# A change to a kernel

A Trainium2 kernel in Tile for eight cores. Each change is traced through the code before it is run; then its result is given, and at the end why.

## The inputs

From the reference program:

~~~python
kernel_name = 'mk_recurrent_d1_jaxref_r4_b4a310'
~~~

The reference program's inputs, by name, type and shape, before any split over the cores:

~~~text
L0_attn_x: bfloat16 [8, 512, 512]
L0_attn_Wq: bfloat16 [512, 512]
L0_attn_Wk: bfloat16 [512, 512]
L0_attn_Wv: bfloat16 [512, 512]
L0_attn_Wo: bfloat16 [512, 512]
L0_ffn_w_fc: bfloat16 [2048, 512]
L0_ffn_w_proj: bfloat16 [512, 2048]
~~~

## The kernel

This version passes the check below.

~~~python
import math
import ml_dtypes
import numpy as np
from concourse import mybir
from concourse.libnrt import PhysicalAddress, get_dma_mask_from_physical, logical_to_physical_core_id
BF = mybir.dt.bfloat16
F32 = mybir.dt.float32
ALU = mybir.AluOpType
ACTF = mybir.ActivationFunctionType
AX = mybir.AxisListType
CORES = ("core_a", "core_b", "hbm")
def input_shard_spec():
    return {
        "L0_attn_x": (CORES, None, None),
        "L0_attn_Wv": (CORES, None),
        "L0_attn_Wo": (CORES, None),
        "L0_ffn_w_fc": (CORES, None),
        "L0_ffn_w_proj": (None, CORES),
    }
def _consts():
    p = np.arange(128)
    t = np.arange(512)
    j = (p % 32) // 2
    inv = np.exp(-math.log(10000.0) * (2.0 * j) / 32.0)
    ang = t[None, :] * inv[:, None]
    rot = np.zeros((128, 128), np.float32)
    for k in range(0, 128, 2):
        rot[k + 1, k] = -1.0
        rot[k, k + 1] = 1.0
    table = np.concatenate([np.cos(ang), np.sin(ang), rot], axis=1)
    return np.eye(128).astype(ml_dtypes.bfloat16), table.astype(ml_dtypes.bfloat16)
def kernel(tc, ins, outs):
    nc = tc.nc
    out = outs[0]
    S = 512
    ET = mybir.EngineType
    x_d = ins["L0_attn_x"][:, :, :].rearrange("b (t p) d -> p (b t) d", p=128)
    w_d = [ins["L0_attn_W" + n][:, :].rearrange("(o p) i -> p o i", p=128) for n in "qk"]
    fc_d = ins["L0_ffn_w_fc"][:, :].rearrange("(o p) i -> p o i", p=128)
    pj_d = ins["L0_ffn_w_proj"][:, :].rearrange("(o p) f -> p o f", p=128)
    id_np, table_np = _consts()
    id_d = nc.inline_tensor(id_np, name="identity")
    cst_d = nc.inline_tensor(table_np, name="rope_table")
    with (
        tc.sbuf_pool(name="big", bufs=1) as big,
        tc.sbuf_pool(name="work", bufs=2) as work,
        tc.sbuf_pool(name="pp", bufs=4) as pp,
        tc.psum_pool(name="ps_s", bufs=2) as ps_s,
        tc.psum_pool(name="ps_mm", bufs=1) as ps_mm,
        tc.psum_pool(name="ps_av", bufs=2) as ps_av,
    ):
        ident = big.tile([128, 128], BF, name="ident")
        x_sb = big.tile([128, 4, S], BF, name="x_sb")
        w_sb = [big.tile([128, 4, 512], BF, name="w_sb%d" % i) for i in range(2)]
        vo_sb = big.tile([128, 512], BF, name="vo_sb")
        allVO = big.tile([128, 8, 4, 128], BF, name="allVO")
        fc_sb = big.tile([128, 2, 512], BF, name="fc_sb")
        pj_sb = big.tile([128, 4, 256], BF, name="pj_sb")
        cst = big.tile([128, 1152], BF, name="cst")
        cos = cst[:, 0:512]
        sin = cst[:, 512:1024]
        rot = cst[:, 1024:1152]
        part_all = big.tile([128, 8, 2], F32, name="part_all")
        allF = big.tile([128, 8, 1024], BF, name="allF")
        allP = big.tile([128, 8, 1028], BF, name="allP")
        ev = [big.tile([128, 8, 512], BF, name="ev%d" % i) for i in range(3)]
        evh = [big.tile([128, 8, 256], BF, name="evh%d" % i) for i in range(2)]
        nc.scalar.preload_act_table_set("gelu_and_others")
        nc.sync.dma_start(out=ident[:], in_=id_d[:, :])
        for tt in range(4):
            nc.sync.dma_start(out=x_sb[:, tt, :], in_=x_d[:, tt, :])
        nc.sync.dma_start(out=w_sb[0][:], in_=w_d[0])
        nc.sync.dma_start(out=fc_sb[:], in_=fc_d)
        nc.sync.dma_start(out=pj_sb[:], in_=pj_d)
        nc.sync.dma_start(out=vo_sb[0:64, :], in_=ins["L0_attn_Wv"][:, :])
        nc.sync.dma_start(out=vo_sb[64:128, :], in_=ins["L0_attn_Wo"][:, :])
        nc.sync.dma_start(out=w_sb[1][:], in_=w_d[1])
        nc.sync.dma_start(out=cst[:], in_=cst_d[:, :])
        for e in evh:
            nc.vector.memset(e[:], 0.0)
        zero = big.tile([128, 128], BF, name="zero")
        nc.gpsimd.memset(zero[:], 0.0)
        mhalf = big.tile([128, 4], F32, name="mhalf")
        nc.gpsimd.memset(mhalf[:], -0.5)
        ones_f = big.tile([128, 128], F32, name="ones_f")
        nc.gpsimd.memset(ones_f[:], 1.0)
        ones_b = big.tile([128, 128], BF, name="ones_b")
        nc.gpsimd.memset(ones_b[:], 1.0)
        v_sb = big.tile([128, 4, 16, 33], BF, name="v_sb")
        nc.gpsimd.memset(v_sb[:, :, :, 32:33], 1.0)
        with (
            tc.collective(
                replica_groups=[list(range(8))],
                shared_outs=[part_all[:], allVO[:], allF[:], allP[:]] + [e[:] for e in ev + evh],
                sems=9,
            ) as cc,
            tc.manual_schedule(engines={ET.PE, ET.Activation, ET.DVE, ET.Pool}),
        ):
            sems = cc.sems
            def gather(k, dst, src):
                inc = cc.remote_dma_broadcast_einops(dst, src, remote_sem=sems[k], repeat="R p f -> S p R f")
                cc.wait_inc(sems[k], inc, acquire=[dst])
            stats = big.tile([128, 4, 6], F32, name="stats")
            mv = big.tile([128, 4, 2], F32, name="mv")
            ve2 = big.tile([128, 4], F32, name="ve2")
            rstd2 = big.tile([128, 4], F32, name="rstd2")
            ve1 = big.tile([128, 4], F32, name="ve1")
            rstd1 = big.tile([128, 4], F32, name="rstd1")
            cfac = big.tile([128, 4], F32, name="cfac")
            xf = big.tile([128, 4, S], BF, name="xf")
            xfT = big.tile([128, 4, S], BF, name="xfT")
            wTq = big.tile([128, 4, 512], BF, name="wTq")
            wTk = big.tile([128, 4, 512], BF, name="wTk")
            def ln_stats(tt):
                nc.vector.bn_stats(stats[:, tt, :], x_sb[:, tt, :])
                nc.vector.bn_aggr(mv[:, tt, :], stats[:, tt, :])
                nc.vector.tensor_scalar(ve2[:, tt : tt + 1], mv[:, tt, 1:2], 1.0 + 1e-6, 1e-11, ALU.mult, ALU.add)
                nc.gpsimd.tensor_tensor(rstd2[:, tt : tt + 1], ve2[:, tt : tt + 1], mhalf[:, tt : tt + 1], ALU.pow)
            nmr = big.tile([128, 4], F32, name="nmr")
            def ln_apply(tt, eng):
                if eng == "a":
                    col = slice(tt, tt + 1)
                    nc.gpsimd.tensor_tensor(nmr[:, col], mv[:, tt, 0:1], rstd2[:, col], ALU.mult)
                    nc.gpsimd.tensor_scalar(nmr[:, col], nmr[:, col], -1.0, None, ALU.mult)
                    nc.scalar.activation(xf[:, tt, :], x_sb[:, tt, :], ACTF.Identity, bias=nmr[:, col], scale=rstd2[:, col])
                    return
                nc.vector.tensor_scalar(xf[:, tt, :], x_sb[:, tt, :], mv[:, tt, 0:1], rstd2[:, tt : tt + 1], ALU.subtract, ALU.mult)
            def xf_transpose(tt):
                pt = ps_av.tile([128, 4, 128], BF, name="av")
                for ic in range(4):
                    nc.tensor.transpose(pt[:, ic, :], xf[:, tt, ic * 128 : (ic + 1) * 128], ident[:])
                return pt
            def w_transpose(src, half):
                pt = ps_mm.tile([128, 4, 256], BF, name="m%d" % half)
                for o in range(2):
                    for ic in range(4):
                        nc.tensor.transpose(pt[:, ic, o * 128 : (o + 1) * 128], src[:, half * 2 + o, ic * 128 : (ic + 1) * 128], ident[:])
                return pt
            def tok(tt):
                return slice(tt * 128, (tt + 1) * 128)
            warm = ps_s.tile([128, 2, 512], F32, name="s")
            for _ in range(36):
                nc.tensor.matmul(warm[:, 0, 0:128], zero[:], zero[:], start=True, stop=True)
            ln_stats(0)
            ln_stats(1)
            ln_apply(0, "a")
            ln_stats(2)
            ln_apply(1, "a")
            ln_stats(3)
            ln_apply(2, "v")
            ln_apply(3, "v")
            nc.gpsimd.tensor_scalar(ve1[:], mv[:, :, 1], 1e-5, None, ALU.add)
            nc.gpsimd.tensor_tensor(rstd1[:], ve1[:], mhalf[:], ALU.pow)
            nc.gpsimd.tensor_tensor(cfac[:], ve2[:], rstd2[:], ALU.mult)
            nc.gpsimd.tensor_tensor(cfac[:], cfac[:], rstd1[:], ALU.mult)
            xp = [xf_transpose(0)]
            nc.vector.tensor_copy(xfT[:, :, tok(0)], xp[0][:])
            wqp = [w_transpose(w_sb[0], 0)]
            nc.scalar.copy(wTq[:, :, 0:256], wqp[0][:])
            for tt in (1, 2, 3):
                xp.append(xf_transpose(tt))
                nc.vector.tensor_copy(xfT[:, :, tok(tt)], xp[tt][:])
            vop = ps_av.tile([128, 4, 128], BF, name="av")
            for ic in range(4):
                nc.tensor.transpose(vop[:, ic, :], vo_sb[:, ic * 128 : (ic + 1) * 128], ident[:])
            mineVO = big.tile([128, 512], BF, name="mineVO")
            nc.scalar.copy(mineVO[:], vop[:].rearrange("p a b -> p (a b)"))
            gather(7, allVO[:].rearrange("p r a b -> p r (a b)"), mineVO[:])
            part = big.tile([128, 2], F32, name="part")
            scr = work.tile([128, 1024], BF, name="scr")
            nc.scalar.activation(scr[:], fc_sb[:].rearrange("p a b -> p (a b)"), ACTF.Abs, accum_out=part[:, 0:1])
            scr = work.tile([128, 1024], BF, name="scr")
            nc.scalar.activation(scr[:], pj_sb[:].rearrange("p a b -> p (a b)"), ACTF.Abs, accum_out=part[:, 1:2])
            qkT = big.tile([128, 2, 4, S], BF, name="qkT")
            def qk(w, c0):
                ps = ps_s.tile([128, 2, 512], F32, name="s")
                wT = (wTq, wTk)[w]
                for k in range(2):
                    c = c0 + k
                    for ic in range(4):
                        nc.tensor.matmul(ps[:, k, :], wT[:, ic, c * 128 : (c + 1) * 128], xfT[:, ic, :], start=ic == 0, stop=ic == 3)
                raw = work.tile([128, 2, 512], BF, name="raw", bufs=3)
                nc.scalar.copy(raw[:], ps[:])
                return raw
            wqp.append(w_transpose(w_sb[0], 1))
            nc.vector.tensor_copy(wTq[:, :, 256:512], wqp[1][:])
            raw_q0 = qk(0, 0)
            pt = ps_av.tile([128, 512], F32, name="av")
            nc.tensor.matmul(pt[:, 0:2], ones_f[:], part[:], start=True, stop=True)
            partm = big.tile([128, 2], F32, name="partm")
            nc.vector.tensor_copy(partm[:], pt[:, 0:2])
            gather(0, part_all[:], partm[:])
            def diagonals(eng, col, n):
                dgs = []
                for k in range(n):
                    dg = work.tile([128, 128], F32, name="dg%d" % k, bufs=1)
                    eng.tensor_scalar(dg[:], ident[:], col[:, k : k + 1], None, ALU.mult)
                    dgs.append(dg)
                return dgs
            def row_broadcast(ps, dgs):
                for k, dg in enumerate(dgs):
                    nc.tensor.matmul(ps[:, k * 128 : (k + 1) * 128], ones_f[:], dg[:], start=True, stop=True)
            dgs = diagonals(nc.vector, cfac, 4)
            rawT = ps_s.tile([128, 2, 1024], BF, name="s")
            for fo in range(2):
                for ic in range(4):
                    nc.tensor.transpose(rawT[:, 0, ic * 256 + fo * 128 : ic * 256 + fo * 128 + 128], fc_sb[:, fo, ic * 128 : (ic + 1) * 128], ident[:])
            for fo in range(2):
                for oc in range(4):
                    nc.tensor.transpose(rawT[:, 1, fo * 512 + oc * 128 : fo * 512 + (oc + 1) * 128], pj_sb[:, oc, fo * 128 : (fo + 1) * 128], ident[:])
            fpT = big.tile([128, 2, 1024], BF, name="fpT")
            nc.scalar.copy(fpT[:, 0, :], rawT[:, 0, :])
            nc.vector.tensor_copy(fpT[:, 1, :], rawT[:, 1, :])
            cb = ps_av.tile([128, 512], F32, name="av")
            row_broadcast(cb, dgs)
            cosc = big.tile([128, 512], BF, name="cosc")
            sinc = big.tile([128, 512], BF, name="sinc")
            nc.vector.tensor_tensor(cosc[:], cb[:], cos, ALU.mult)
            nc.vector.tensor_tensor(sinc[:], cb[:], sin, ALU.mult)
            wkp = [w_transpose(w_sb[1], 0)]
            nc.scalar.copy(wTk[:, :, 0:256], wkp[0][:])
            raw_q1 = qk(0, 2)
            wkp.append(w_transpose(w_sb[1], 1))
            nc.vector.tensor_copy(wTk[:, :, 256:512], wkp[1][:])
            def rope(w, c0, raw):
                qc = work.tile([128, 2, 512], BF, name="qc")
                qs = work.tile([128, 2, 512], BF, name="qs")
                for k in range(2):
                    nc.gpsimd.tensor_tensor(qc[:, k, :], raw[:, k, :], cosc[:], ALU.mult)
                    ps = ps_av.tile([128, 512], F32, name="av")
                    nc.tensor.matmul(ps[:], rot, raw[:, k, :], start=True, stop=True)
                    nc.vector.tensor_tensor(qs[:, k, :], ps[:], sinc[:], ALU.mult)
                nc.vector.tensor_tensor(qkT[:, w, c0 : c0 + 2, :], qc[:], qs[:], ALU.add)
            tot = big.tile([128, 2], F32, name="tot")
            gam = big.tile([128, 2], F32, name="gam")
            thr = big.tile([128, 2], F32, name="thr")
            nthr = big.tile([128, 2], F32, name="nthr")
            mineF = big.tile([128, 1024], BF, name="mineF")
            mineP = big.tile([128, 1028], BF, name="mineP")
            def thresholds():
                nc.vector.tensor_reduce(tot[:], part_all[:].rearrange("p r f -> p f r"), AX.X, ALU.add)
                nc.vector.tensor_scalar(nthr[:], tot[:], -0.5 / 1048576.0, -0.5e-6, ALU.mult, ALU.add)
                nc.vector.tensor_scalar(thr[:], tot[:], 0.5 / 1048576.0, 0.5e-6, ALU.mult, ALU.add)
                nc.vector.tensor_scalar(gam[:], tot[:], 1.0 / 1048576.0, None, ALU.mult)
            def ternary(t, k):
                neg = work.tile([128, 1024], BF, name="scr")
                pos = work.tile([128, 1024], BF, name="scr")
                nc.vector.tensor_scalar(neg[:], fpT[:, k, :], nthr[:, k : k + 1], None, ALU.is_lt)
                nc.vector.tensor_scalar(pos[:], fpT[:, k, :], thr[:, k : k + 1], None, ALU.is_gt)
                nc.vector.tensor_tensor(t, pos[:], neg[:], ALU.subtract)
            def values_of(tt):
                ps = ps_mm.tile([128, 512], F32, name="m%d" % (tt % 2))
                for ic in range(4):
                    nc.tensor.matmul(ps[:], xfT[:, ic, tok(tt)], allVO[:, :, ic, 0:64], start=ic == 0, stop=ic == 3)
                nc.scalar.activation(v_sb[:, tt, :, 0:32], ps[:].rearrange("p (h d) -> p h d", h=16), ACTF.Copy, scale=cfac[:, tt : tt + 1])
            raw_k0 = qk(1, 0)
            thresholds()
            ternary(mineF[:], 0)
            gather(1, allF[:], mineF[:])
            rope(0, 0, raw_q0)
            raw_k1 = qk(1, 2)
            rope(0, 2, raw_q1)
            ternary(mineP[:, 0:1024], 1)
            values_of(0)
            rc = ps_av.tile([128, 4], F32, name="av")
            values_of(1)
            for oc in range(4):
                for fo in range(2):
                    o = fo * 512 + oc * 128
                    nc.tensor.matmul(rc[:, oc : oc + 1], mineP[:, o : o + 128], ones_b[:, 0:1], start=fo == 0, stop=fo == 1)
            nc.vector.tensor_copy(mineP[:, 1024:1028], rc[:])
            gather(2, allP[:], mineP[:])
            rope(1, 0, raw_k0)
            values_of(2)
            values_of(3)
            rope(1, 2, raw_k1)
            hT = big.tile([128, 16, S], BF, name="hT")
            st_ps = ps_av.tile([128, 2, 4], F32, name="av")
            nc.tensor.matmul(st_ps[:].rearrange("p a b -> p (a b)"), zero[:], zero[:, 0:8], start=True, stop=False, skip_group_check=True)
            sums = {}
            def up(r):
                ps = ps_s.tile([128, 2, 512], F32, name="s")
                for fo in range(2):
                    for ic in range(4):
                        o = ic * 256 + fo * 128
                        nc.tensor.matmul(ps[:, fo, :], allF[:, r, o : o + 128], xfT[:, ic, :], start=ic == 0, stop=ic == 3)
                h = hT[:, 2 * r : 2 * r + 2, :]
                nc.scalar.activation(h, ps[:], ACTF.Gelu, scale=gam[:, 0:1])
                h1 = work.tile([128, S], BF, name="h1")
                nc.gpsimd.tensor_tensor(h1[:], hT[:, 2 * r, :], hT[:, 2 * r + 1, :], ALU.add)
                sq = work.tile([128, 2, S], BF, name="sq")
                nc.vector.tensor_tensor(sq[:], h, h, ALU.mult)
                h2 = work.tile([128, S], BF, name="h2")
                nc.vector.tensor_tensor(h2[:], sq[:, 0, :], sq[:, 1, :], ALU.add)
                sums[r] = (h1, h2)
            def hidden_stats(r):
                for k, h in enumerate(sums.pop(r)):
                    for tt in range(4):
                        nc.tensor.matmul(st_ps[:, k, tt : tt + 1], h[:, tok(tt)], ones_b[:, 0:1], start=False, stop=r == 7, skip_group_check=True)
            rs = big.tile([128, 512], F32, name="rs")
            for r in range(8):
                up(r)
                if r >= 2:
                    hidden_stats(r - 2)
                if r == 5:
                    rcs = big.tile([128, 4], F32, name="rcs")
                    nc.vector.tensor_reduce(rcs[:], allP[:, :, 1024:1028].rearrange("p r f -> p f r"), AX.X, ALU.add)
                    dgs = diagonals(nc.vector, rcs, 4)
                if r == 7:
                    rb = ps_mm.tile([128, 512], F32, name="m1")
                    row_broadcast(rb, dgs)
                    nc.vector.tensor_copy(rs[:], rb[:])
            nc.scalar.preload_act_table_set("exp_and_others")
            inv_sqrt = 1.0 / math.sqrt(32.0)
            group = {0: 4, 1: 2, 2: 1, 3: 1}
            units = [(qt, c0, group[qt]) for qt in range(4) for c0 in range(0, 4, group[qt])]
            recs = [big.tile([128, nh, 4, 1], F32, name="rec%d" % u) for u, (_, _, nh) in enumerate(units)]
            pes = {}
            gates = {}
            ctxs = {}
            ctxTs = {}
            pos = {}
            nm = big.tile([128, 4], F32, name="nm")
            hs = big.tile([128, 4], F32, name="hs")
            def scores(u):
                qt, c0, nh = units[u]
                n = qt + 1
                ps = [ps_s.tile([128, 2, 512], F32, name="s") for _ in range(2)]
                for ci in range(nh):
                    for kc in range(n):
                        for j in range(4):
                            o = (ci * n + kc) * 128
                            nc.tensor.matmul(
                                ps[j // 2][:, j % 2, o : o + 128],
                                qkT[j * 32 : j * 32 + 32, 1, c0 + ci, tok(kc)],
                                qkT[j * 32 : j * 32 + 32, 0, c0 + ci, tok(qt)],
                                start=True,
                                stop=True,
                            )
                for half in range(2):
                    pe = pp.tile([128, 2, nh, n, 128], BF, name="pe")
                    nc.scalar.activation(
                        pe[:].rearrange("p b c k q -> p b (c k q)"), ps[half][:, :, 0 : nh * n * 128], ACTF.Exp, scale=inv_sqrt
                    )
                    nc.gpsimd.affine_select(
                        pe[:, :, :, qt, :], pe[:, :, :, qt, :],
                        pattern=[[0, 2], [0, nh], [1, 128]], compare_op=ALU.is_ge, fill=0.0, base=0, channel_multiplier=-1,
                    )
                    pes[u, half] = pe
            def values(u, part):
                qt, c0, nh = units[u]
                n = qt + 1
                nc2 = min(nh, 2)
                av = ps_av.tile([128, nc2, 4, 33], F32, name="av")
                for j in range(4):
                    pe = pes[u, j // 2]
                    for ci in range(nc2):
                        h = (c0 + part * 2 + ci) * 4 + j
                        for kc in range(n):
                            nc.tensor.matmul(av[:, ci, j, :], pe[:, j % 2, part * 2 + ci, kc, :], v_sb[:, kc, h, :], start=kc == 0, stop=kc == n - 1)
                ctx = work.tile([128, nc2, 4, 32], BF, name="ctx")
                rec = recs[u][:, part * 2 : part * 2 + nc2]
                nc.vector.reciprocal(rec, av[:, :, :, 32:33])
                nc.vector.tensor_tensor(ctx[:], av[:, :, :, 0:32], rec.to_broadcast([128, nc2, 4, 32]), ALU.mult)
                ctxs[u, part] = ctx
            def flip(u, part):
                nc2 = min(units[u][2], 2)
                ctx = ctxs.pop((u, part))
                ct = ps_av.tile([128, nc2, 128], BF, name="av")
                for ci in range(nc2):
                    nc.tensor.transpose(ct[:, ci, :], ctx[:, ci].rearrange("p a b -> p (a b)"), ident[:])
                ctxT = work.tile([128, nc2, 128], BF, name="ctxT", bufs=3)
                nc.vector.tensor_copy(ctxT[:], ct[:])
                ctxTs[u, part] = ctxT
            def wo(u, part):
                qt, c0, nh = units[u]
                nc2 = min(nh, 2)
                ctxT = ctxTs.pop((u, part))
                for ci in range(nc2):
                    c = c0 + part * 2 + ci
                    if c == 0:
                        pos[qt] = ps_mm.tile([128, 512], F32, name="m1")
                    po = pos[qt]
                    if qt == 3 and c == 3:
                        for k in range(2):
                            nc.tensor.matmul(po[:, k * 256 : k * 256 + 256], ctxT[:, ci, :], allVO[:, k * 4 : k * 4 + 4, c, 64:128], start=False, stop=True, skip_group_check=True)
                            finish_half(k)
                    else:
                        nc.tensor.matmul(po[:], ctxT[:, ci, :], allVO[:, :, c, 64:128], start=c == 0, stop=c == 3, skip_group_check=True)
                        if c == 3:
                            finish(qt)
            def gate(qt):
                th, hu = gates[qt]
                g = work.tile([128, 512], BF, name="g", bufs=2)
                nc.vector.scalar_tensor_tensor(g[:], th[:], 1.0, hu[:], ALU.add, ALU.mult)
                gates[qt] = g
            def finish(qt):
                sg = work.tile([128, 512], BF, name="sg")
                nc.vector.tensor_tensor(sg[:], pos[qt][:], gates[qt][:], ALU.mult)
                y = work.tile([128, 512], BF, name="y")
                nc.vector.tensor_tensor(y[:], sg[:], x_sb[:, qt, :], ALU.add)
                gather(3 + qt, ev[qt][:], y[:])
                nc.sync.dma_start(out=out[:, tok(qt), :].rearrange("r p d -> p r d"), in_=ev[qt][:])
            def finish_half(k):
                cols = slice(k * 256, k * 256 + 256)
                sg = work.tile([128, 256], BF, name="sgh")
                nc.vector.tensor_tensor(sg[:], pos[3][:, cols], gates[3][:, cols], ALU.mult)
                y = work.tile([128, 256], BF, name="yh")
                nc.vector.tensor_tensor(y[:], sg[:], x_sb[:, 3, cols], ALU.add)
                sem = sems[(6, 8)[k]]
                for arm in tc.SwitchCoreId([ET.Pool], n=512):
                    node, base = arm.pa.node_id, arm.logical - arm.logical % 8
                    to, masks = PhysicalAddress.from_phys(logical_to_physical_core_id(base, node, trn_type="TRN2")), []
                    for r in range(8):
                        masks.append(get_dma_mask_from_physical(logical_to_physical_core_id(base + r, node, trn_type="TRN2"), to.phys))
                    me = arm.logical % 8
                    cc.remote_dma(evh[k][:, me, :], y[:], remote_sem=sem, pid=to.pnc, routing_id=to.rid, dma_engine_mask=masks[me])
                    if me == 0:
                        cc.wait_inc(sem, sum(bin(m).count("1") for m in masks), acquire=[evh[k][:]])
                nc.sync.dma_start(out=out[:, tok(3), cols].rearrange("r p d -> p r d"), in_=evh[k][:])
            def norm_factors():
                hm = big.tile([128, 2, 4], F32, name="hm")
                nc.vector.tensor_scalar(hm[:], st_ps[:], 1.0 / 2048.0, None, ALU.mult)
                nc.vector.tensor_scalar(nm[:], hm[:, 0, :], -1.0, None, ALU.mult)
                hv = big.tile([128, 4], F32, name="hv")
                nc.vector.tensor_tensor(hv[:], hm[:, 0, :], hm[:, 0, :], ALU.mult)
                nc.vector.tensor_tensor(hv[:], hm[:, 1, :], hv[:], ALU.subtract)
                nc.vector.tensor_scalar(hv[:], hv[:], 0.0, 1e-6, ALU.max, ALU.add)
                nc.gpsimd.tensor_tensor(hs[:], hv[:], mhalf[:], ALU.pow)
                nc.vector.tensor_scalar(hs[:], hs[:], gam[:, 1:2], 0.5, ALU.mult, ALU.mult)
            def down(qt):
                ps = ps_mm.tile([128, 512], F32, name="m0")
                for c in range(16):
                    nc.tensor.matmul(ps[:], hT[:, c, tok(qt)], allP[:, c // 2, (c % 2) * 512 : (c % 2) * 512 + 512], start=c == 0, stop=c == 15)
                    if c < 15:
                        yield
                u = work.tile([128, 512], F32, name="u")
                nc.vector.scalar_tensor_tensor(u[:], rs[:], nm[:, qt : qt + 1], ps[:], ALU.mult, ALU.add)
                th = work.tile([128, 512], F32, name="th")
                nc.scalar.activation(th[:], u[:], ACTF.Tanh, scale=hs[:, qt : qt + 1])
                hu = work.tile([128, 512], BF, name="hu")
                nc.vector.tensor_scalar(hu[:], u[:], hs[:, qt : qt + 1], None, ALU.mult)
                gates[qt] = (th, hu)
                yield
            steps = [gen for qt in range(4) for gen in [down(qt)] * 16]
            progress = [0]
            def fill(k):
                for _ in range(min(k, len(steps))):
                    next(steps.pop(0))
                    progress[0] += 1
            gated = [0]
            def gate_ready():
                while gated[0] < 4 and progress[0] >= 16 * (gated[0] + 1) + 2:
                    gate(gated[0])
                    gated[0] += 1
            hidden_stats(6)
            fill(5)
            scores(0)
            hidden_stats(7)
            norm_factors()
            fill(11)
            plan = {0: (2, 3, 2), 1: (2, 3, 0), 2: (2, 3, 0)}
            ready = []
            for u in range(len(units)):
                qt, c0, nh = units[u]
                a, b, c = plan.get(u, (2, 3, 0))
                if u + 1 < len(units):
                    scores(u + 1)
                gate_ready()
                for it in ready:
                    wo(*it)
                ready = []
                fill(a)
                for part in range((nh + 1) // 2):
                    values(u, part)
                    fill(b)
                    flip(u, part)
                    ready.append((u, part))
                fill(c)
            fill(64)
            while gated[0] < 4:
                gate(gated[0])
                gated[0] += 1
            for it in ready:
                wo(*it)
~~~

## The check

Each version is built for the chip and then run in the instruction-level simulator with its race detector on. The run must end, and the outputs must be finite and agree with the reference within bounds. A version can fail by a data race, a semaphore race, a deadlock, NaN or inf, wrong values, a read of memory that it has not written, or a refusal by the build. The simulator fills memory that was never written with NaN and refuses most reads of bytes that still belong to an earlier tile. Tile gives a tile its slot at its first write; tiles of one tag take their slots in the order in which the code first writes them, while other ready work may be reordered; a deadlock over slots is found when the kernel is built.

## Change 1, to the kernel above

~~~diff
--- before.py
+++ after.py
@@ -113,17 +113,12 @@
             wTk = big.tile([128, 4, 512], BF, name="wTk")
             def ln_stats(tt):
                 nc.vector.bn_stats(stats[:, tt, :], x_sb[:, tt, :])
+            def ln_moments(tt):
                 nc.vector.bn_aggr(mv[:, tt, :], stats[:, tt, :])
-                nc.vector.tensor_scalar(ve2[:, tt : tt + 1], mv[:, tt, 1:2], 1.0 + 1e-6, 1e-11, ALU.mult, ALU.add)
-                nc.gpsimd.tensor_tensor(rstd2[:, tt : tt + 1], ve2[:, tt : tt + 1], mhalf[:, tt : tt + 1], ALU.pow)
-            nmr = big.tile([128, 4], F32, name="nmr")
-            def ln_apply(tt, eng):
-                if eng == "a":
-                    col = slice(tt, tt + 1)
-                    nc.gpsimd.tensor_tensor(nmr[:, col], mv[:, tt, 0:1], rstd2[:, col], ALU.mult)
-                    nc.gpsimd.tensor_scalar(nmr[:, col], nmr[:, col], -1.0, None, ALU.mult)
-                    nc.scalar.activation(xf[:, tt, :], x_sb[:, tt, :], ACTF.Identity, bias=nmr[:, col], scale=rstd2[:, col])
-                    return
+            def ln_scale(a, b):
+                nc.vector.tensor_scalar(ve2[:, a:b], mv[:, a:b, 1], 1.0 + 1e-6, 1e-11, ALU.mult, ALU.add)
+                nc.gpsimd.tensor_tensor(rstd2[:, a:b], ve2[:, a:b], mhalf[:, a:b], ALU.pow)
+            def ln_apply(tt):
                 nc.vector.tensor_scalar(xf[:, tt, :], x_sb[:, tt, :], mv[:, tt, 0:1], rstd2[:, tt : tt + 1], ALU.subtract, ALU.mult)
             def xf_transpose(tt):
                 pt = ps_av.tile([128, 4, 128], BF, name="av")
@@ -138,28 +133,47 @@
                 return pt
             def tok(tt):
                 return slice(tt * 128, (tt + 1) * 128)
+            def diagonals(eng, col, n):
+                dgs = []
+                for k in range(n):
+                    dg = work.tile([128, 128], F32, name="dg%d" % k, bufs=1)
+                    eng.tensor_scalar(dg[:], ident[:], col[:, k : k + 1], None, ALU.mult)
+                    dgs.append(dg)
+                return dgs
+            def row_broadcast(ps, dgs):
+                for k, dg in enumerate(dgs):
+                    nc.tensor.matmul(ps[:, k * 128 : (k + 1) * 128], ones_f[:], dg[:], start=True, stop=True)
             warm = ps_s.tile([128, 2, 512], F32, name="s")
-            for _ in range(36):
+            for _ in range(64):
                 nc.tensor.matmul(warm[:, 0, 0:128], zero[:], zero[:], start=True, stop=True)
             ln_stats(0)
             ln_stats(1)
-            ln_apply(0, "a")
+            ln_moments(0)
+            ln_moments(1)
             ln_stats(2)
-            ln_apply(1, "a")
+            ln_scale(0, 2)
             ln_stats(3)
-            ln_apply(2, "v")
-            ln_apply(3, "v")
+            ln_moments(2)
+            ln_moments(3)
+            ln_apply(0)
+            ln_scale(2, 4)
+            ln_apply(1)
+            ln_apply(2)
+            ln_apply(3)
             nc.gpsimd.tensor_scalar(ve1[:], mv[:, :, 1], 1e-5, None, ALU.add)
             nc.gpsimd.tensor_tensor(rstd1[:], ve1[:], mhalf[:], ALU.pow)
             nc.gpsimd.tensor_tensor(cfac[:], ve2[:], rstd2[:], ALU.mult)
             nc.gpsimd.tensor_tensor(cfac[:], cfac[:], rstd1[:], ALU.mult)
-            xp = [xf_transpose(0)]
-            nc.vector.tensor_copy(xfT[:, :, tok(0)], xp[0][:])
             wqp = [w_transpose(w_sb[0], 0)]
             nc.scalar.copy(wTq[:, :, 0:256], wqp[0][:])
-            for tt in (1, 2, 3):
+            xp = []
+            for tt in range(4):
                 xp.append(xf_transpose(tt))
-                nc.vector.tensor_copy(xfT[:, :, tok(tt)], xp[tt][:])
+                if tt % 2:
+                    nc.vector.tensor_copy(xfT[:, :, tok(tt)], xp[tt][:])
+                else:
+                    nc.scalar.copy(xfT[:, :, tok(tt)], xp[tt][:])
+            dgs = diagonals(nc.vector, cfac, 4)
             vop = ps_av.tile([128, 4, 128], BF, name="av")
             for ic in range(4):
                 nc.tensor.transpose(vop[:, ic, :], vo_sb[:, ic * 128 : (ic + 1) * 128], ident[:])
@@ -190,17 +204,6 @@
             partm = big.tile([128, 2], F32, name="partm")
             nc.vector.tensor_copy(partm[:], pt[:, 0:2])
             gather(0, part_all[:], partm[:])
-            def diagonals(eng, col, n):
-                dgs = []
-                for k in range(n):
-                    dg = work.tile([128, 128], F32, name="dg%d" % k, bufs=1)
-                    eng.tensor_scalar(dg[:], ident[:], col[:, k : k + 1], None, ALU.mult)
-                    dgs.append(dg)
-                return dgs
-            def row_broadcast(ps, dgs):
-                for k, dg in enumerate(dgs):
-                    nc.tensor.matmul(ps[:, k * 128 : (k + 1) * 128], ones_f[:], dg[:], start=True, stop=True)
-            dgs = diagonals(nc.vector, cfac, 4)
             rawT = ps_s.tile([128, 2, 1024], BF, name="s")
             for fo in range(2):
                 for ic in range(4):
@@ -222,11 +225,14 @@
             raw_q1 = qk(0, 2)
             wkp.append(w_transpose(w_sb[1], 1))
             nc.vector.tensor_copy(wTk[:, :, 256:512], wkp[1][:])
-            def rope(w, c0, raw):
+            def rope_cos(raw):
                 qc = work.tile([128, 2, 512], BF, name="qc")
+                for k in range(2):
+                    nc.gpsimd.tensor_tensor(qc[:, k, :], raw[:, k, :], cosc[:], ALU.mult)
+                return qc
+            def rope_sin(w, c0, raw, qc):
                 qs = work.tile([128, 2, 512], BF, name="qs")
                 for k in range(2):
-                    nc.gpsimd.tensor_tensor(qc[:, k, :], raw[:, k, :], cosc[:], ALU.mult)
                     ps = ps_av.tile([128, 512], F32, name="av")
                     nc.tensor.matmul(ps[:], rot, raw[:, k, :], start=True, stop=True)
                     nc.vector.tensor_tensor(qs[:, k, :], ps[:], sinc[:], ALU.mult)
@@ -253,30 +259,24 @@
                 for ic in range(4):
                     nc.tensor.matmul(ps[:], xfT[:, ic, tok(tt)], allVO[:, :, ic, 0:64], start=ic == 0, stop=ic == 3)
                 nc.scalar.activation(v_sb[:, tt, :, 0:32], ps[:].rearrange("p (h d) -> p h d", h=16), ACTF.Copy, scale=cfac[:, tt : tt + 1])
+            qc_q0 = rope_cos(raw_q0)
+            thresholds()
             raw_k0 = qk(1, 0)
-            thresholds()
             ternary(mineF[:], 0)
             gather(1, allF[:], mineF[:])
-            rope(0, 0, raw_q0)
+            qc_q1 = rope_cos(raw_q1)
+            rope_sin(0, 0, raw_q0, qc_q0)
             raw_k1 = qk(1, 2)
-            rope(0, 2, raw_q1)
-            ternary(mineP[:, 0:1024], 1)
+            qc_k0 = rope_cos(raw_k0)
+            rope_sin(0, 2, raw_q1, qc_q1)
             values_of(0)
-            rc = ps_av.tile([128, 4], F32, name="av")
             values_of(1)
-            for oc in range(4):
-                for fo in range(2):
-                    o = fo * 512 + oc * 128
-                    nc.tensor.matmul(rc[:, oc : oc + 1], mineP[:, o : o + 128], ones_b[:, 0:1], start=fo == 0, stop=fo == 1)
-            nc.vector.tensor_copy(mineP[:, 1024:1028], rc[:])
-            gather(2, allP[:], mineP[:])
-            rope(1, 0, raw_k0)
+            qc_k1 = rope_cos(raw_k1)
+            rope_sin(1, 0, raw_k0, qc_k0)
             values_of(2)
             values_of(3)
-            rope(1, 2, raw_k1)
+            ternary(mineP[:, 0:1024], 1)
             hT = big.tile([128, 16, S], BF, name="hT")
-            st_ps = ps_av.tile([128, 2, 4], F32, name="av")
-            nc.tensor.matmul(st_ps[:].rearrange("p a b -> p (a b)"), zero[:], zero[:, 0:8], start=True, stop=False, skip_group_check=True)
             sums = {}
             def up(r):
                 ps = ps_s.tile([128, 2, 512], F32, name="s")
@@ -300,9 +300,20 @@
             rs = big.tile([128, 512], F32, name="rs")
             for r in range(8):
                 up(r)
+                if r == 0:
+                    rope_sin(1, 2, raw_k1, qc_k1)
+                    rc = ps_mm.tile([128, 4], F32, name="m0")
+                    for oc in range(4):
+                        for fo in range(2):
+                            o = fo * 512 + oc * 128
+                            nc.tensor.matmul(rc[:, oc : oc + 1], mineP[:, o : o + 128], ones_b[:, 0:1], start=fo == 0, stop=fo == 1)
+                    nc.vector.tensor_copy(mineP[:, 1024:1028], rc[:])
+                    gather(2, allP[:], mineP[:])
+                    st_ps = ps_av.tile([128, 2, 4], F32, name="av")
+                    nc.tensor.matmul(st_ps[:].rearrange("p a b -> p (a b)"), zero[:], zero[:, 0:8], start=True, stop=False, skip_group_check=True)
                 if r >= 2:
                     hidden_stats(r - 2)
-                if r == 5:
+                if r == 6:
                     rcs = big.tile([128, 4], F32, name="rcs")
                     nc.vector.tensor_reduce(rcs[:], allP[:, :, 1024:1028].rearrange("p r f -> p f r"), AX.X, ALU.add)
                     dgs = diagonals(nc.vector, rcs, 4)
@@ -401,33 +412,37 @@
                 nc.vector.tensor_tensor(y[:], sg[:], x_sb[:, qt, :], ALU.add)
                 gather(3 + qt, ev[qt][:], y[:])
                 nc.sync.dma_start(out=out[:, tok(qt), :].rearrange("r p d -> p r d"), in_=ev[qt][:])
+            yh = {}
             def finish_half(k):
                 cols = slice(k * 256, k * 256 + 256)
                 sg = work.tile([128, 256], BF, name="sgh")
                 nc.vector.tensor_tensor(sg[:], pos[3][:, cols], gates[3][:, cols], ALU.mult)
-                y = work.tile([128, 256], BF, name="yh")
-                nc.vector.tensor_tensor(y[:], sg[:], x_sb[:, 3, cols], ALU.add)
-                sem = sems[(6, 8)[k]]
+                yh[k] = work.tile([128, 256], BF, name="yh")
+                nc.vector.tensor_tensor(yh[k][:], sg[:], x_sb[:, 3, cols], ALU.add)
+            def send_last():
+                pair = (sems[6], sems[8])
                 for arm in tc.SwitchCoreId([ET.Pool], n=512):
                     node, base = arm.pa.node_id, arm.logical - arm.logical % 8
-                    to, masks = PhysicalAddress.from_phys(logical_to_physical_core_id(base, node, trn_type="TRN2")), []
-                    for r in range(8):
-                        masks.append(get_dma_mask_from_physical(logical_to_physical_core_id(base + r, node, trn_type="TRN2"), to.phys))
-                    me = arm.logical % 8
-                    cc.remote_dma(evh[k][:, me, :], y[:], remote_sem=sem, pid=to.pnc, routing_id=to.rid, dma_engine_mask=masks[me])
+                    cores = [logical_to_physical_core_id(base + r, node, trn_type="TRN2") for r in range(8)]
+                    masks = [get_dma_mask_from_physical(c, cores[0]) for c in cores]
+                    to, me = PhysicalAddress.from_phys(cores[0]), arm.logical % 8
+                    for k in range(2):
+                        cc.remote_dma(evh[k][:, me, :], yh[k][:], remote_sem=pair[k], pid=to.pnc, routing_id=to.rid, dma_engine_mask=masks[me])
                     if me == 0:
-                        cc.wait_inc(sem, sum(bin(m).count("1") for m in masks), acquire=[evh[k][:]])
-                nc.sync.dma_start(out=out[:, tok(3), cols].rearrange("r p d -> p r d"), in_=evh[k][:])
-            def norm_factors():
-                hm = big.tile([128, 2, 4], F32, name="hm")
-                nc.vector.tensor_scalar(hm[:], st_ps[:], 1.0 / 2048.0, None, ALU.mult)
-                nc.vector.tensor_scalar(nm[:], hm[:, 0, :], -1.0, None, ALU.mult)
+                        for k in range(2):
+                            cc.wait_inc(pair[k], sum(bin(m).count("1") for m in masks), acquire=[evh[k][:]])
+                for k in range(2):
+                    nc.sync.dma_start(out=out[:, tok(3), k * 256 : k * 256 + 256].rearrange("r p d -> p r d"), in_=evh[k][:])
+            def norm_mean():
+                nc.vector.tensor_scalar(nm[:], st_ps[:, 0, :], -1.0 / 2048.0, None, ALU.mult)
+            def norm_scale():
                 hv = big.tile([128, 4], F32, name="hv")
-                nc.vector.tensor_tensor(hv[:], hm[:, 0, :], hm[:, 0, :], ALU.mult)
-                nc.vector.tensor_tensor(hv[:], hm[:, 1, :], hv[:], ALU.subtract)
+                hq = big.tile([128, 4], F32, name="hq")
+                nc.vector.tensor_scalar(hv[:], st_ps[:, 1, :], 1.0 / 2048.0, None, ALU.mult)
+                nc.vector.tensor_tensor(hq[:], nm[:], nm[:], ALU.mult)
+                nc.vector.tensor_tensor(hv[:], hv[:], hq[:], ALU.subtract)
                 nc.vector.tensor_scalar(hv[:], hv[:], 0.0, 1e-6, ALU.max, ALU.add)
                 nc.gpsimd.tensor_tensor(hs[:], hv[:], mhalf[:], ALU.pow)
-                nc.vector.tensor_scalar(hs[:], hs[:], gam[:, 1:2], 0.5, ALU.mult, ALU.mult)
             def down(qt):
                 ps = ps_mm.tile([128, 512], F32, name="m0")
                 for c in range(16):
@@ -436,6 +451,8 @@
                         yield
                 u = work.tile([128, 512], F32, name="u")
                 nc.vector.scalar_tensor_tensor(u[:], rs[:], nm[:, qt : qt + 1], ps[:], ALU.mult, ALU.add)
+                if qt == 0:
+                    nc.vector.tensor_scalar(hs[:], hs[:], gam[:, 1:2], 0.5, ALU.mult, ALU.mult)
                 th = work.tile([128, 512], F32, name="th")
                 nc.scalar.activation(th[:], u[:], ACTF.Tanh, scale=hs[:, qt : qt + 1])
                 hu = work.tile([128, 512], BF, name="hu")
@@ -450,36 +467,39 @@
                     progress[0] += 1
             gated = [0]
             def gate_ready():
-                while gated[0] < 4 and progress[0] >= 16 * (gated[0] + 1) + 2:
+                while gated[0] < 4 and (progress[0] >= 16 * (gated[0] + 1) + 2 or not steps):
                     gate(gated[0])
                     gated[0] += 1
             hidden_stats(6)
             fill(5)
             scores(0)
             hidden_stats(7)
-            norm_factors()
+            norm_mean()
+            norm_scale()
             fill(11)
-            plan = {0: (2, 3, 2), 1: (2, 3, 0), 2: (2, 3, 0)}
+            last = len(units) - 1
             ready = []
-            for u in range(len(units)):
-                qt, c0, nh = units[u]
-                a, b, c = plan.get(u, (2, 3, 0))
-                if u + 1 < len(units):
-                    scores(u + 1)
-                gate_ready()
+            def flip_ready():
+                for it in ready:
+                    flip(*it)
+            def wo_ready():
                 for it in ready:
                     wo(*it)
-                ready = []
-                fill(a)
+                ready.clear()
+            for u, (qt, c0, nh) in enumerate(units):
+                if u < last:
+                    scores(u + 1)
+                flip_ready()
+                gate_ready()
+                fill(2)
                 for part in range((nh + 1) // 2):
                     values(u, part)
-                    fill(b)
-                    flip(u, part)
+                    if part == 0:
+                        wo_ready()
+                    fill(2 + (u < 6))
+                for part in range((nh + 1) // 2):
                     ready.append((u, part))
-                fill(c)
-            fill(64)
-            while gated[0] < 4:
-                gate(gated[0])
-                gated[0] += 1
-            for it in ready:
-                wo(*it)
+            flip_ready()
+            gate_ready()
+            wo_ready()
+            send_last()
~~~

### Trace

1. Hunks in order.
 - LN split into `ln_stats`, `ln_moments`, `ln_scale(a, b)`, `ln_apply`. `nmr` and the ScalarE form go. Touches `mv`, `ve2`, `rstd2`, `xf`.
 - `diagonals` and `row_broadcast` are defined earlier; warm-up goes from 36 to 64 matmuls; the weight transpose precedes the x transposes; `xfT` copies alternate ScalarE/VectorE; `dgs` is built earlier (tags dg0..dg3, bufs=1).
 - `rope` splits into `rope_cos` (Pool, tag qc) and `rope_sin` (tags av, qs).
 - `ternary(mineP)`, `rc` (now tag m0), `gather(2)`, `st_ps` and the last `rope_sin` move. `rcs` moves from r=5 to r=6.
 - `finish_half` only computes; `send_last` sends both halves under one switch (sems 6 and 8).
 - `norm_factors` becomes `norm_mean` and `norm_scale`; the `gam` multiply moves into `down(0)`.
 - The unit loop is rewritten: flips come one unit later, `wo` after the first values part.

2. LN. `ln_scale(0, 2)` reads `mv[:, 0:2, 1]`, a [128,2] view with step 2, after `ln_moments(0)` and `(1)`. `ln_scale(2, 4)` follows moments 2 and 3. Each `ln_apply(tt)` follows the scale of its range, with `ln_apply(1)` covered by the first call. `cfac` reads all of `ve2` and `rstd2` after both calls. Pool's pow operands are SBUF only. No column of `ve2` or `rstd2` is read unwritten, and no `nmr` reader remains.

3. Transposes. `w_transpose(w_sb[0], 0)` fills m0: 4*256*2 = 2048 bytes, one bank. The four x transposes use two av slots; the third needs the ScalarE copy of the first, emitted earlier. `vop` is fifth and needs the third's copy, also earlier. Does early `diagonals` block on its single-slot tags? Its tiles are read by `row_broadcast(cb, dgs)`, and the next `diagonals` call, at r=6, comes after that. The names resolve because both functions are now defined before use.

4. Rope slots. Tag raw has 3 slots: q0, q1, k0, k1. `raw_k1` takes q0's slot; q0's readers are `rope_cos(raw_q0)` and the rot matmuls in `rope_sin(0, 0, ...)`, both emitted before `qk(1, 2)`. Tag qc has 2 slots: `qc_k0` takes `qc_q0`'s slot after the add in `rope_sin(0, 0, ...)`, emitted just earlier. `qc_k1` takes `qc_q1`'s slot after `rope_sin(0, 2, ...)`, again earlier. No first write precedes a release it needs. `cosc` and `sinc` are written before any rope call.

5. Moved mineP block at r=0. Could PE wait on something behind itself? PE order is up(0), rot for k1, rc, st_ps seed. up(0) needs allF, sent by `gather(1)` earlier on every core. VectorE order is ternary P, sq(0), h2(0), qs for k1, the rc copy. ternary P needs `fpT` and thresholds only, so rc can run. `rc` takes m0, last held by `values_of(2)`, whose ScalarE copy is earlier. The two-matmul groups for each oc finish before the next start clears the bank's bits, so the Trainium skill's PSUM rule about two open groups is not broken.

6. `st_ps` is the third av tile of that block, after two rot tiles whose VectorE reads are emitted before it. It is seeded at r=0 and first accumulated by `hidden_stats(0)` at r=2. Does another start hit its bank? No av tile is written between there and the norm reads, and the other slot is another bank. Its last reads are in `norm_scale`, before the first `values`. `gather(2)` is sent after the rc copy fills 1024:1028, the rcs reduce at r=6 reads after it, and the first `down` read of allP comes after the up loop.

7. h1/h2 with 2 slots: up(2) writes over h1(0), read by `hidden_stats(0)` emitted after up(2). Is that a cycle? Pool's h1(2) waits on PE matmuls that follow up(2)'s matmuls; those wait on allF and on s slots freed by Gelu, not on Pool's h1(2). It closes without a loop. sq and h2 behave likewise: VectorE h2(2) waits for `hidden_stats(0)`, and PE needs only earlier VectorE results. At r=7 rb uses m1, free since `values_of(3)`; its dgs were formed at r=6.

8. Norm. `nm` = -mean, and `hq` = nm*nm = mean squared, so hv is the same variance. `hs` gets pow on Pool. The multiply by `gam` and 0.5 stands in `down(0)` under `if qt == 0`, after u and before Tanh. `fill(5)` plus `fill(11)` reach exactly the 16th step, so the tail runs after `norm_scale`. It runs once, and no earlier reader of `hs` exists.

9. Unit loop by hand; 1+2+4+4 = 11 units, progress starts at 16.
 - u=0: gate test 16>=18 false; fill to 18; values(0,0), 21; values(0,1), 24. Two ctx slots used.
 - u=1: flips (0,0),(0,1); 24>=18, gate(0); 26; values(1,0) takes a ctx slot freed by a flip; wo c=0..3, finish(0) with the gate formed; 29.
 - u=2: flip(1,0); 29>=34 false; 31; wo c=0,1 on pos[1]; 34.
 - u=3: 34>=34, gate(1); 36; wo c=2,3, finish(1); 39.
 - u=4: 41, 44. u=5: 46, 49. u=6: 49>=50 false; 51; wo c=2; then fill(2), 53.
 - u=7: 53>=50, gate(2) just before wo(6) calls finish(2); 57.
 - u=8: 59, 61. u=9: 63, 64, steps empty.
 - u=10: `not steps` gives gate(3); wo c=2. After the loop: flip(10), wo c=3, both halves.
 Every finish meets a formed `g`, not the tuple.

10. Slots in that loop. pe: 4 slots, two per unit; scores(u+1) reuses those of u-1, read by values(u-1) earlier. ctxT: 3 slots, at most two live, and wo(0,*) precedes flip(2,0). th and hu: the third pair at step 48 (u=5) needs gate(0), at u=1; the fourth at step 64 needs gate(1), at u=3. g: gate(2) needs finish(0), gate(3) needs finish(1). m1: pos[1] follows finish(0), pos[2] (u=4) follows finish(1) (u=3), pos[3] (u=8) follows finish(2) (u=7). av: each ct or av needs a VectorE reader two tiles earlier, always emitted before it. All waits point backward.

11. Last send. Are both yh tiles live? Tag yh has bufs=2, and `yh[k]` keeps each until `remote_dma`. One semaphore per half remains; core 0 waits on each for the summed mask bits of eight senders, which matches one send per core per half. A shared count was the suspicion; `remote_sem=pair[k]` keeps them apart. The mask argument becomes `cores[0]` instead of `to.phys`; `to` was built from that same value. All sends precede the waits on core 0, so no cross-core cycle forms. Output DMAs read `evh[k]` after the switch, whose arms hold `acquire=[evh[k][:]]`. How the builder joins an arm with two DMAs is not printed.

12. Space: nmr and hm go, hq comes (16 bytes a partition), so the total does not grow. PSUM keeps the same tags, 4+2+2 banks.

13. Weighing: no certain or schedule-dependent fault was found. The riskiest new access is the pair of sends in one switch, closed by separate `pair[k]` counts and acquires; next is gate(2) at u=7, closed by 53>=50. The forecast is a pass.

Verdict before the run: it passes the check (chance of passing: 86 in 100).

### Result

The version passed the check.

## Why change 1 passed

A near version read memory that it had not written, or went out of bounds:

~~~text
concourse.bass_interp.WorkerFailure: Worker process crashed during simulation: 7 (exit code 1), 8 (exit code 1)
Worker 7 raised RuntimeError: Attempt to read data for sbuf tensor hs_732 (id: 117) accessed memory that's uninitialized
(The other workers' errors are in this exception's `raised`, and on stderr.)
~~~

From that version to this one:

~~~diff
--- before.py
+++ after.py
@@ -444,5 +444,4 @@
                 nc.vector.tensor_scalar(hv[:], hv[:], 0.0, 1e-6, ALU.max, ALU.add)
                 nc.gpsimd.tensor_tensor(hs[:], hv[:], mhalf[:], ALU.pow)
-                nc.vector.tensor_scalar(hs[:], hs[:], gam[:, 1:2], 0.5, ALU.mult, ALU.mult)
             def down(qt):
                 ps = ps_mm.tile([128, 512], F32, name="m0")
@@ -453,4 +452,6 @@
                 u = work.tile([128, 512], F32, name="u")
                 nc.vector.scalar_tensor_tensor(u[:], rs[:], nm[:, qt : qt + 1], ps[:], ALU.mult, ALU.add)
+                if qt == 0:
+                    nc.vector.tensor_scalar(hs[:], hs[:], gam[:, 1:2], 0.5, ALU.mult, ALU.mult)
                 th = work.tile([128, 512], F32, name="th")
                 nc.scalar.activation(th[:], u[:], ACTF.Tanh, scale=hs[:, qt : qt + 1])
@@ -475,6 +476,6 @@
             hidden_stats(7)
             norm_mean()
+            norm_scale()
             fill(11)
-            norm_scale()
             last = len(units) - 1
             ready = []
~~~

The easiest place to break was `hs`. It is written by Pool's pow inside `norm_scale()`, and its first readers outside `norm_scale()` stand in the tail of `down(0)`: in the printed version the multiply by `gam[:, 1:2]`, and in both versions Tanh with `scale=hs[:, qt : qt + 1]`, and `hu`. `down` yields 15 times before its last matmul, so the 16th step runs that tail. `fill(5)` plus `fill(11)` make exactly 16 steps, so the tail is emitted inside `fill(11)`.

The printed `norm_scale()` stands just before `fill(11)`, so the write comes first and the dependency is recorded.

In the near version the call stood after `fill(11)`. The tail was emitted while `hs` had no writer, and a read emitted before its write has nothing to wait for. The message fits: `sbuf tensor hs_732` "accessed memory that's uninitialized". It does not name the reader; likely the Tanh or the `hu` operation. The rule comes from the code's emission order, and the message confirms it. The order of the tail against the call decides the case. What a chip would have read there is not run.

The trace in hindsight. The forecast was right. Step 8 decided it: it counted `fill(5)` plus `fill(11)` to the 16th step and placed the tail after `norm_scale`. Step 13 ranked the pair of sends as riskiest, but the near run shows that the order around `hs` was the closer danger.

Step 11 is false in "core 0 waits on each" and "All sends precede the waits on core 0": `cc.wait_inc` as called only declares a count, executes nothing and holds no engine. The later reads of `evh`, the output DMAs, wait through `acquire`, and after the join they wait for the largest count over the arms. Its open doubt about the join rested on unprinted builder behaviour; the pass settles that for the checker. The recounts in steps 9, 10 and 12 hold.

To carry over. When a change splits or moves a computation around a generator that is advanced in fixed steps, count which step emits each reader and check that the writer's call is emitted before that step.
